# A change to a kernel

A Trainium2 kernel in raw Bass. Each change is traced through the code before it is run; then its result is given, and at the end why.

## The inputs

From the reference program:

~~~python
kernel_name = 'mk_lm_tower_d1_tok_ids1024_r4_fee1c9'
_drawn_inputs = setup_inputs
def setup_inputs(seed: int=0):
    np.random.seed(seed)
    _w = jnp.asarray
    def _rec_inputs():
        import jax
        import jax.numpy as jnp
        _rk = jax.random.key(seed)
        x = jax.random.randint(jax.random.fold_in(_rk, 1), (8, 256), 0, 31993, jnp.int32)
        return x
    x = _rec_inputs()
    def _L0_tok_setup():
        import jax, jax.numpy as jnp
        import numpy as np
        VOCAB_SIZE = 8000
        EMBED_DIM = 256
        def _trunc_normal(key, shape, lo=-3.0, hi=3.0):
            return jax.random.truncated_normal(key, lo, hi, shape, dtype=jnp.float32)
        key = jax.random.key(seed)
        k_x, k_w = jax.random.split(key)
        x = jax.random.randint(k_x, (4, 512), 0, VOCAB_SIZE, dtype=jnp.int64 if jax.config.read('jax_enable_x64') else jnp.int32)
        embeddings = _trunc_normal(k_w, (VOCAB_SIZE, EMBED_DIM))
        return {'x': x, 'embeddings': embeddings}
    _L0_tok_all = _L0_tok_setup()
    _L0_tok_in = {k: v for k, v in _L0_tok_all.items() if k in ('embeddings',)}
    del _L0_tok_all
    def _L0_attn_setup():
        import jax, jax.numpy as jnp
        import numpy as np
        N_HEADS = 16
        def _rotate_half(t):
            shp = t.shape
            t2 = t.reshape(*shp[:-1], shp[-1] // 2, 2)
            return jnp.stack((-t2[..., 1], t2[..., 0]), axis=-1).reshape(shp)
        key = jax.random.key(seed)
        k1, k2, k3 = jax.random.split(key, 3)
        B, N, D = (2, 512, 256)
        x = jax.random.normal(k1, (B, N, D), dtype=jnp.float32)
        w_qkv = jax.random.normal(k2, (D, 3 * D), dtype=jnp.float32) * D ** (-0.5)
        w_proj = jax.random.normal(k3, (D, D), dtype=jnp.float32) * D ** (-0.5)
        return {'x': x, 'w_qkv': w_qkv, 'w_proj': w_proj}
    _L0_attn_all = _L0_attn_setup()
    _L0_attn_in = {k: v for k, v in _L0_attn_all.items() if k in ('w_qkv', 'w_proj')}
    del _L0_attn_all
    def _L0_ffn_setup():
        import jax, jax.numpy as jnp
        import numpy as np
        B, S, H, E = (2, 2048, 256, 8)
        SCALE = 0.5
        key = jax.random.key(seed)
        k1, k2 = jax.random.split(key)
        x = jax.random.normal(k1, (B, S, H), dtype=jnp.float32)
        gate_w = jax.random.normal(k2, (E, H), dtype=jnp.float32) * 0.02
        coeff = SCALE * (1.0 + 0.05 * jnp.arange(E, dtype=jnp.float32))
        expert_w = coeff[:, None, None] * jnp.eye(H, dtype=jnp.float32)
        return {'x': x, 'gate_w': gate_w, 'expert_w': expert_w}
    _L0_ffn_all = _L0_ffn_setup()
    _L0_ffn_in = {k: v for k, v in _L0_ffn_all.items() if k in ('gate_w', 'expert_w')}
    del _L0_ffn_all
    return {'x': x, 'L0_tok_embeddings': _L0_tok_in['embeddings'], 'L0_attn_w_qkv': _L0_attn_in['w_qkv'], 'L0_attn_w_proj': _L0_attn_in['w_proj'], 'L0_ffn_gate_w': _L0_ffn_in['gate_w'], 'L0_ffn_expert_w': _L0_ffn_in['expert_w']}
def setup_inputs(seed=0):
    import zlib
    import numpy as np
    out = dict(_drawn_inputs(seed))
    spreads = {}
    factors = {}
    for name, (base, spread) in spreads.items():
        noise = np.random.default_rng([zlib.crc32(name.encode()), seed]).standard_normal(out[name].shape)
        drawn = base * np.exp(spread * noise) if base else spread * noise
        out[name] = jnp.asarray(drawn.astype(out[name].dtype))
    for name, factor in factors.items():
        out[name] = (out[name] * factor).astype(out[name].dtype)
    return out
~~~

## The kernel

This version passes the check below. Parts that the changes do not touch are left out, as marked.

~~~python
from contextlib import ExitStack
import numpy as np
import concourse.bass as bass
from concourse import mybir
F32 = mybir.dt.float32
F32R = mybir.dt.float32r
I32 = mybir.dt.int32
U32 = mybir.dt.uint32
ALU = mybir.AluOpType
ACT = mybir.ActivationFunctionType
AX = mybir.AxisListType
P = 128
# ... lines 13 to 15 left out
N_EXP = 8
STACKS = 3
VALS = 3
ROUTED = 6
BLOCKS = ROUTED * 2 + N_EXP - 1
PAIRS = (BLOCKS + 1) // 2
REGION = (ROUTED * 2 + 1) * P
NOWHERE = 1 << 30
def rope_tables(n, hd):
# ... lines 25 to 29 left out
    both = np.stack([cos, sin], axis=1).astype(np.float32)
    return np.ascontiguousarray(both.reshape(n // P, P, 2, hd).transpose(1, 0, 2, 3))
def position_tables(n_rows):
# ... lines 33 to 35 left out
    flat = [e, e * REGION - 1, np.arange(ROUTED * 2) * P, (e[None, :] <= e[:, None]).reshape(-1), j,
            (j[:, None] * P + e[None, :] * REGION).reshape(-1), e * n_rows]
    flat = np.concatenate(flat)[None, :].repeat(P, 0)
    return np.ascontiguousarray(np.concatenate([flat, p + 1, p + P * np.arange(ROUTED * 2)[None, :]], 1).astype(np.float32))
def tower(nc, x, emb, w_qkv, w_proj, gate_w, expert_w, rope, ramp, out):
    NB, N, _ = out.shape
    V, D = emb.shape
    HD = rope.shape[3]
    NH = D // HD
    NT = N // P
    C = D // P
    GROUPS = NH // 4
    SCALE = float(HD) ** -0.5
    KS = 3 * HD
    KM = KS + 2
    assert NT == 2 and C == 2 and NH == 16 and HD == 16 and NB % 2 == 0
    with ExitStack() as ctx:
# ... lines 53 to 56 left out
        def sem(name):
            return ctx.enter_context(nc.semaphore(name))
        rope_sb = sb("rope_sb", [P, NT, 2, HD])
        tables = sb("tables", [P, ramp.shape[1]])
        at = np.cumsum([0, N_EXP, N_EXP, ROUTED * NT, N_EXP * N_EXP, BLOCKS, BLOCKS * N_EXP, N_EXP, 1, ROUTED * NT])
        ramp_sb, tab_start, tab_full, tab_lower, tab_block, tab_row, tab_column, tab_next, tab_ids = [
            tables[:, int(a):int(z)] for a, z in zip(at, at[1:])]
# ... lines 64 to 76 left out
        ids = sb("ids", [P, NB * NT], I32)
        h0 = sb("h0", [P, NB * NT, D])
# ... lines 79 to 85 left out
        ROW = 2 * D + 4
        with ExitStack() as late:
            def over(name, shape, dt=F32):
                return late.enter_context(nc.sbuf_tensor(name, shape, dt))
            blank = over("blank", [P, ROW])
            blank_at = over("blank_at", [P, N_EXP], U32)
            n_rows = over("n_rows", [P, N_EXP])
            fuller = over("fuller", [P, N_EXP, ROUTED * NT])
# ... lines 94 to 107 left out
            block_column = over("block_column", [P, BLOCKS], I32)
            result = [over(f"result{i}", [P, 2, D]) for i in range(2)]
            res = over("res", [P, NT, D])
        rope_a = sb("rope_a", [P, NT, 2 * NH, HD])
        rope_b = sb("rope_b", [P, NT, 2 * NH, HD])
        qk = sb("qk", [P, NT, 4, HD, 8])
        parts = sb("parts", [P, 2, 4, N], F32R)
        Q_LOW, Q_HIGH, K_HIGH, K_LOW = range(4)
        with nc.sbuf_tensor("ew_raw", [P, C, N_EXP * D], F32) as ew_raw:
            pass
        late_stacks = sb("late_stacks", [P, 8, 2, N], F32R)
        stacks = [sb(f"stacks{i}", [P, 8, 2, N], F32R) for i in range(2)] + [late_stacks]
        vals = [sb(f"vals{i}", [P, NT, NH, STRIP]) for i in range(VALS)]
        block_high = [stacks[0][:, 2 * i, :, :].rearrange("p j n -> p (j n)") for i in range(2)]
        block_low = [stacks[0][:, 2 * i + 1, :, :].rearrange("p j n -> p (j n)") for i in range(2)]
# ... lines 123 to 130 left out
        o_rs = sb("o_rs", [P, NT, NH])
        o_n = sb("o_n", [P, NT, NH, HD])
# ... lines 133 to 145 left out
        ends = [tab_start] + [sb(f"ends{b}", [P, N_EXP])[:, :] for b in range(ROUTED)]
        row_no = sb("row_no", [P, NT])
        row_at = sb("row_at", [P, ROUTED, NT], U32)
# ... lines 149 to 156 left out
        wide_raw = ew_raw[:, :, :].rearrange("p c n -> p (c n)")
        fetched = [[wide_raw[:, (2 * i + j) * ROW:(2 * i + j + 1) * ROW] for j in range(2)] for i in range(3)]
        sorted_rows = nc.dram_tensor("sorted_rows", [N_EXP * REGION, ROW], F32, kind="Internal").ap()
# ... lines 160 to 169 left out
        ids_in, rope_in, wp_in, ew_in, gw_in = map(sem, "ids_in rope_in wp_in ew_in gw_in".split())
        wqkv_in = [sem(f"wqkv_in{c}") for c in range(C)]
        gathered = [sem(f"gathered{b}") for b in range(NB)]
        h_zero, filled, pool_filled, ident_ok, identr_ok = map(sem, "h_zero filled pool_filled ident_ok identr_ok".split())
        wqkv_h_ok, wqkv_l_ok, wp_h_ok, wp_l_ok = map(sem, "wqkv_h_ok wqkv_l_ok wp_h_ok wp_l_ok".split())
        ew_h_ok, ew_l_ok, gw_h_ok, gw_l_ok = map(sem, "ew_h_ok ew_l_ok gw_h_ok gw_l_ok".split())
        f_stats, f_moments, f_var, f_rstd, f_normed = map(sem, "f_stats f_moments f_var f_rstd f_normed".split())
        xt_ps, xh_ok, xl_ok, v_ps, v_ok, qk_ps = map(sem, "xt_ps xh_ok xl_ok v_ps v_ok qk_ps".split())
        roped, rotated, qkt_ps, qkh_ok, qkl_ok, ones_ok = map(
            sem, "roped rotated qkt_ps qkh_ok qkl_ok ones_ok".split())
        ones_in = sem("ones_in")
        stack_in = sem("stack_in")
        s_ps, max_ok, mh_ok, ml_ok, mt_ps, mt_ok = map(sem, "s_ps max_ok mh_ok ml_ok mt_ps mt_ok".split())
        m_in = [sem("m_in0"), sem("m_in1")]
        t_ps, exp_ok, o_ps, o_ok = map(sem, "t_ps exp_ok o_ps o_ok".split())
        ot_ps, ors_ok, on_ok, ont_ps, oh_ok, ol_ok, proj_ps, h1_ok = map(
            sem, "ot_ps ors_ok on_ok ont_ps oh_ok ol_ok proj_ps h1_ok".split())
        g_stats, g_moments, g_var, g_rstd, g_normed, base_ok = map(
            sem, "g_stats g_moments g_var g_rstd g_normed base_ok".split())
        yt_ps, yh_ok, yl_ok, gate_ps, gate_ok, gatet_ps, score_ok, top_ok, at_ok, mask_ok = map(
            sem, "yt_ps yh_ok yl_ok gate_ps gate_ok gatet_ps score_ok top_ok at_ok mask_ok".split())
        exp_ps, acc_ok, res_ok, out_ok = map(sem, "expert_ps acc_ok res_ok out_ok".split())
        upper_ok, every_ok, blank_ok, row_ids_ok = map(sem, "upper_ok every_ok blank_ok row_ids_ok".split())
        place_ps, place_ok, placed_ok, ends_ok, row_no_ok, row_at_ok = map(
            sem, "place_ps place_ok placed_ok ends_ok row_no_ok row_at_ok".split())
        blank_at_ok, plan_ok, blanks_out = map(sem, "blank_at_ok plan_ok blanks_out".split())
        rows_out = [sem("rows_out0"), sem("rows_out1")]
        block_in = [sem(f"block_in{i}") for i in range(3)]
        bt_ps, bh_ok, bl_ok, block_ps, block_ok = map(sem, "bt_ps bh_ok bl_ok block_ps block_ok".split())
        routed_out = [sem("routed_out0"), sem("routed_out1")]
        SLOTS = 16
        VISITS = 8
        UNITS = 8
        FRONT = dict(stats=-8, norm=-6, x=-5, x_low=-4, qk0=-3, qk1=-1, rotate0=-2, rotate1=0, t0=1, low0=2, t1=3, low1=4, v=5)
        EARLY = dict(stats=-8, norm=-6, x=-5, x_low=-4, qk0=-3, qk1=-2, rotate0=-2, rotate1=-1, t0=0, low0=1, t1=1, low1=2, v=3)
        SECOND = dict(stats=-13, norm=-13, x=-12, x_low=-11, qk0=-10, qk1=-9, rotate0=-9, rotate1=-8, t0=-6, low0=-5, t1=-5,
# ... lines 206 to 211 stand in the diff
            return k < 4
        def front(k, what):
# ... lines 214 to 220 stand in the diff
            return 0 <= b + k < NB
        def steps(step):
            for b in range(-3, NB + 2):
                step(b, b % 2)
        def front_bank(k, t):
            return e_bank if early(k) and t == 1 else f_bank
        def first(b):
            return b == -2
        def second(b):
            return b == -1
        def score_pair(b, v):
            return t_pair if b == 0 and v % 2 else s_pair
        def maxima_slot(b):
            return 9 if b < 3 else 11
        def place(h):
            return 64 * (h % 2), h // 2
        def head(h):
            return 8 * (h % 2) + h // 2
        expert_banks = [e_bank, f_bank] + s_bank
        turn_bank = [f_bank, e_bank]
# ... lines 241 to 249 stand in the diff
        def fetches(m):
            return sum(16 * len(blocks_of(i)) for i in range(m % 3, m + 1, 3))
# ... lines 252 to 261 stand in the diff
            if value > 0:
                engine.wait_ge(semaphore, value)
        block = ctx.enter_context(nc.Block())
        @block.sync
        def _(sp):
            sp.sem_inc(out_ok, 16)
            sp.dma_start(ids[:, :], x).then_inc(ids_in, 16)
            for c in range(C):
                sp.dma_start(wqkv_raw[:, c, :], w_qkv[c * P:(c + 1) * P, :]).then_inc(wqkv_in[c], 16)
            sp.dma_start(rope_sb[:, :, :, :], rope).then_inc(rope_in, 16)
            sp.dma_start(tables[:, :], ramp).then_inc(rope_in, 16)
            sp.dma_start(gw_raw[:, :, :], gate_w).then_inc(gw_in, 16)
# ... lines 274 to 280 stand in the diff
                    r = 64 * half + KS
                    sp.dma_start(stacks[b % STACKS][r:r + 2, 4 * u:4 * u + 4, 0, :].bitcast(F32),
                                 max_rows[8 * half:8 * half + 8, u, :].bitcast(F32)).then_inc(m_in[u], 16)
            def restack(b):
                wait(sp, qkl_ok, b * NT + NT)
# ... lines 286 to 299 stand in the diff
                    sp.wait_ge(blanks_out, 16 * N_EXP)
                    for i in range(2):
                        sp.wait_ge(rows_out[i], 16 * NT * ROUTED // 2)
                if m >= 3:
                    sp.wait_ge(routed_out[(m - 3) % 2], sent(m - 3))
                for j in blocks_of(m):
                    row = sp.value_load(block_row[0:1, j:j + 1], min_val=0, max_val=N_EXP * REGION - P)
                    sp.dma_start(fetched[m % 3][j % 2], sorted_rows[bass.ds(row, P), :]).then_inc(block_in[m % 3], 16)
            def store(b):
# ... lines 309 to 319 stand in the diff
                    maximum(b + 1, 0)
# ... lines 321 to 326 stand in the diff
            def ones_rows(i):
# ... lines 328 to 334 stand in the diff
            for m in (PAIRS - 2, PAIRS - 1):
                sp.wait_ge(routed_out[m % 2], sent(m))
        @block.gpsimd
        def _(pool):
            g = nc.gpsimd
            pool.sem_inc(res_ok, 1)
            g.memset(ident[:, :], 0.0).then_inc(pool_filled, 1)
            g.memset(neg_half[:, :], -0.5).then_inc(pool_filled, 1)
            pool.wait_ge(pool_filled, 2)
            g.affine_select(out=ident[:, :], in_=ident[:, :], compare_op=ALU.not_equal, fill=1.0, base=0,
                            pattern=[[-1, P]], channel_multiplier=1).then_inc(ident_ok, 1)
# ... lines 346 to 350 left out
                g.affine_select(out=upper[:, :], in_=upper[:, :], compare_op=ALU.is_ge, fill=0.0, base=0,
                                pattern=[[1, P]], channel_multiplier=-1).then_inc(upper_ok, 1)
            def number_rows(b):
                wait(pool, rows_out[b % 2], 16 * NT * (b // 2))
                g.tensor_scalar(row_ids[b % 2], tab_ids[:, b * NT:(b + 1) * NT].rearrange("p (t o) -> p t o", o=1)
                                .broadcast_to([P, NT, ROW - 2 * D]), 0.0, None, ALU.add).then_inc(row_ids_ok, 1)
            def send_rows(b):
                wait(pool, row_at_ok, b + 1)
                wait(pool, row_ids_ok, b + 1)
                wait(pool, base_ok, b + 1)
                for t in range(NT):
# ... lines 362 to 373 stand in the diff
            def send_results(m):
                wait(pool, block_ok, m + 1)
                for j in blocks_of(m):
                    g.indirect_dma_start(out.rearrange("b n d -> (b n) d"),
                                         bass.IndirectOffsetOnAxis(ap=fetched[m % 3][j % 2][:, 2 * D:2 * D + 1].bitcast(U32), axis=0),
                                         result[m % 2][:, j % 2, :], None, bounds_check=NB * N - 1,
                                         oob_is_err=False).then_inc(routed_out[m % 2], 16)
            def gather(b):
                for j in range(b * NT, (b + 1) * NT):
                    pool.wait_ge(h_zero, b + 1)
                    g.indirect_dma_start(h0[:, j, :], None, emb, bass.IndirectOffsetOnAxis(ap=ids[:, j:j + 1], axis=0),
# ... lines 385 to 406 left out
            def finish(b):
                wait(pool, acc_ok, (b - ROUTED) * 16 + 17)
                wait(pool, out_ok, (b - ROUTED) * 16 + 16)
                g.tensor_tensor(res[:, :, :], acc[:, 0, :, :], acc[:, 1, :, :], ALU.add).then_inc(res_ok, 1)
            def expert_weights(ks):
                for k in ks:
                    pool.wait_ge(ew_h_ok, k + 1)
                    w = slice(k % 4 * 2 * D, (k % 4 + 1) * 2 * D)
                    g.tensor_tensor(ew_l[:, k // 4, w], ew_raw[:, k // 4, w], ew_h[:, k // 4, w].bitcast(F32),
                                    ALU.subtract).then_inc(ew_l_ok, 1)
# ... lines 417 to 420 left out
            def step(b, p):
                for s in range(SLOTS):
                    g_at = SLOTS * b + s
# ... lines 424 to 426 left out
                    for k in batches(front, "stats", g_at):
                        f_rs_of(k)
                    for k in batches(post, "stats", g_at):
                        g_rs_of(k)
                    for k in batches(post, "g_norm", g_at):
                        residuals(k)
                    for k in range(ROUTED):
                        if g_at == place_at(k):
                            number_rows(k)
                            send_rows(k)
                            if k == ROUTED - 1:
                                send_blanks()
# ... lines 439 to 445 stand in the diff
                    if s == 6 and b == -2:
                        gather(2)
                        gather(3)
                    if s == 6 and b in (-1, 0):
                        gather(2 * b + 6)
# ... lines 451 to 458 stand in the diff
            gather(1)
            steps(step)
        @block.tensor
        def _(pe):
            mm = nc.tensor.matmul
            tr = nc.tensor.transpose
            def product(o, xh, xl, wh, wl):
                n = 0
                for c in range(C):
                    for a, w in ((xh, wh), (xl, wh), (xh, wl)):
                        m = mm(o, a(c), w(c), start=(n == 0), stop=(n == 3 * C - 1))
# ... lines 470 to 509 left out
            def scores_wait(b, v, half):
                if v == 0:
                    wait(pe, stack_in, b * 160 + 160)
                done = 2 * v - 2 if b == 0 else b * NH + 2 * v
                wait(pe, max_ok, done - half)
            def scores_tile(b, v, half, t):
                r, pair = place(2 * v + half)
                m = mm(score_pair(b, v)[:, half, t * N:(t + 1) * N], stacks[b % STACKS][r:r + KS, pair, 0, t * P:(t + 1) * P],
                       stacks[b % STACKS][r:r + KS, pair, 1, :], start=True, stop=True)
                if t == NT - 1:
                    m.then_inc(s_ps, 1)
            def max_transpose(b, u):
                wait(pe, o_ok, (b - 1) * GROUPS + (4 if u else 1 if maxima_slot(b) == 9 else 2))
                wait(pe, ml_ok, b * 2 + u + 1)
                for t in range(NT):
                    m = tr(o_bank[0:16, N + t * P:N + (t + 1) * P].bitcast(F32R),
                           max_parts[:, u, t, :, :, :].rearrange("p i a j -> p (i a j)"), ident_r[:, :])
                m.then_inc(mt_ps, 1)
            def t_scores_wait(b, v, half):
                if v == 0 and b == 0:
                    pe.wait_ge(ones_in, 64)
                    pe.wait_ge(wp_l_ok, 1)
                    pe.wait_ge(gw_l_ok, 1)
                    pe.wait_ge(max_ok, NH)
                if v == 0 and b == 2:
                    pe.wait_ge(ones_in, 96)
                if v % 4 == 0:
                    wait(pe, m_in[v // 4], b * 32 + 32)
                wait(pe, exp_ok, b * NH + 2 * v + half - 1)
            def t_scores_tile(b, v, half, c):
                r, pair = place(2 * v + half)
                m = mm(t_pair[:, half, c * N:(c + 1) * N], stacks[b % STACKS][r:r + KM, pair, 1, c * P:(c + 1) * P],
                       stacks[b % STACKS][r:r + KM, pair, 0, :], start=True, stop=True)
                if c == NT - 1:
                    m.then_inc(t_ps, 1)
            def visit(b, v):
                for half in range(2):
                    if here(b, 0):
                        t_scores_wait(b, v, half)
                    if here(b, 1):
# ... lines 550 to 562 left out
            def outputs(b, g):
                wait(pe, exp_ok, b * NH + 4 * g + 4)
# ... lines 565 to 574 left out
            def o_transpose(b, t):
# ... lines 576 to 578 left out
                elif not last(b):
# ... lines 580 to 583 left out
            def on_transpose(b):
                wait(pe, on_ok, b * NT + NT)
                for c in range(C):
                    for t in range(NT):
                        k = (c * NT + t) * P
                        m = tr(m_bank[:, k:k + P],
                               o_n[:, t, c * NH // C:(c + 1) * NH // C, :].rearrange("p h d -> p (h d)"), ident[:, :])
# ... lines 591 to 604 left out
            def gate(b, p):
# ... lines 606 to 618 left out
            def experts(b, p, n):
                banks, k = expert_banks, b - ROUTED
                u, t = n // NT, n % NT
                if k == 0 and n == 0:
                    wait(pe, block_ok, PAIRS)
# ... lines 624 to 628 left out
            def count_places(b):
                p = b % 2
                if b == 0:
                    pe.wait_ge(upper_ok, 1)
                    pe.wait_ge(every_ok, 1)
                    wait(pe, qkl_ok, 4 * NT)
                wait(pe, row_at_ok, b)
                wait(pe, mask_ok, b * NT + NT)
                mm(e_bank[:, 0:N_EXP], upper[:, :], mask[:, p, 0, :], start=True, stop=True)
                mm(e_bank[:, N_EXP:2 * N_EXP], upper[:, :], mask[:, p, 1, :], start=True, stop=False)
                mm(e_bank[:, N_EXP:2 * N_EXP], every[:, :], mask[:, p, 0, :], start=False, stop=True)
# ... lines 640 to 646 stand in the diff
                    wait(pe, v_ok, NB)
                if m == 1:
                    wait(pe, row_at_ok, ROUTED)
                for j in blocks_of(m):
                    for c in range(C):
                        k = (j % 2 * C + c) * P
                        i = tr(turn_bank[m % 2][:, k:k + P], fetched[m % 3][j % 2][:, c * P:(c + 1) * P], ident[:, :])
                i.then_inc(bt_ps, 1)
            def block_products(m):
                if m == 0:
                    pe.wait_ge(ew_l_ok, 8)
                    wait(pe, max_ok, NB * NH)
# ... lines 659 to 665 stand in the diff
                                lambda c: ew_h[:, c, bass.ds(w, D)], lambda c: ew_l[:, c, bass.ds(w, D)])
                i.then_inc(block_ps, 1)
            def step(b, p):
                for s in range(SLOTS):
                    g_at = SLOTS * b + s
                    if s % 2 == 0:
                        visit(b, s // 2)
                    if here(b, 0) and s == 3:
                        max_transpose(b, 1)
                    if here(b, 1) and s == maxima_slot(b + 1):
                        max_transpose(b + 1, 0)
                    for k in batches(post, "o1", g_at):
                        if not last(k):
# ... lines 679 to 681 left out
                    for k in batches(post, "proj", g_at):
                        if last(k):
# ... lines 684 to 686 left out
                    for k in batches(post, "gate", g_at):
                        gate(k, k % 2)
                    for k in batches(post, "gate_t", g_at):
# ... lines 690 to 696 left out
                        for k in batches(front, f"t{t}", g_at):
                            qk_transpose(k, t)
                    for k in batches(front, "v", g_at):
                        project_v(k)
                    if here(b, -1) and s == 1:
                        outputs(b - 1, 3)
                    if here(b, 0) and s in (5, 9, 13):
                        outputs(b, (s - 5) // 4)
                    for k in range(ROUTED):
                        if g_at == place_at(k):
                            count_places(k)
# ... lines 708 to 714 stand in the diff
                    for k in batches(post, "o0", g_at):
                        o_transpose(k, 0)
                        if last(k):
                            o_transpose(k, 1)
                    for k in batches(post, "proj", g_at):
                        if not last(k):
                            out_project(k)
            pe.wait_ge(ident_ok, 1)
            pe.wait_ge(identr_ok, 1)
            pe.wait_ge(filled, VALS)
            steps(step)
        @block.scalar
        def _(act):
# ... lines 728 to 732 left out
            def values(b):
                wait(act, v_ps, b + 1)
                copy(vals[b % VALS][:, :, :, 0:HD], f_bank[:, :].rearrange("p (t h d) -> p t h d", t=NT, h=NH)).then_inc(v_ok, 1)
# ... lines 736 to 743 left out
            def exp(b, v):
                if v % 2 == 0:
                    wait(act, o_ps, b * GROUPS + v // 2 - 1)
                for half in range(2):
                    wait(act, t_ps, b * NH + 2 * v + half + 1)
# ... lines 749 to 761 left out
            def block_top(m):
                n = len(blocks_of(m)) * D
# ... lines 764 to 769 left out
            def expert_weights(k):
                if k == 0:
                    act.wait_ge(ew_in, 16)
                w = slice(k % 4 * 2 * D, (k % 4 + 1) * 2 * D)
                copy(ew_h[:, k // 4, w], ew_raw[:, k // 4, w]).then_inc(ew_h_ok, 1)
            def step(b, p):
                for s in range(SLOTS):
                    g_at = SLOTS * b + s
# ... lines 778 to 789 left out
                    for t in range(NT):
                        for k in batches(front, f"t{t}", g_at):
                            qk_high(k, t)
                    for k in batches(front, "v", g_at):
                        values(k)
                    if here(b, 1) and s == maxima_slot(b + 1):
                        max_row(b + 1, 0)
                    for k in batches(post, "y", g_at):
                        y_high(k, k % 2)
                    for k in batches(post, "gate", g_at):
                        gate_row(k)
# ... lines 801 to 808 stand in the diff
                        act.wait_ge(gw_in, 16)
                        copy(gw_parts[:, :, 0, :], gw_raw[:, :, :]).then_inc(gw_h_ok, 1)
            for c in range(C):
                act.wait_ge(wqkv_in[c], 16)
                copy(wqkv_h[:, c, :], wqkv_raw[:, c, :]).then_inc(wqkv_h_ok, 1)
            act.wait_ge(filled, VALS)
            steps(step)
        @block.vector
        def _(dve):
            v = nc.vector
            def norm_stats(b, src, st, mv, stats, moments):
                for t in range(NT):
                    v.bn_stats(st[:, t, :], src(t)).then_inc(stats, 1)
                for t in range(NT):
                    wait(dve, stats, b * NT + t + 1)
# ... lines 824 to 837 left out
            def rotate(b, t):
# ... lines 839 to 841 left out
                src = front_bank(b, t)[:, :].rearrange("p (h d) -> p h d", d=HD)
                cos = rope_sb[:, t, 0:1, :].broadcast_to([P, 2 * NH, HD])
                v.tensor_tensor(rope_a[:, t, :, :], src, cos, ALU.mult).then_inc(roped, 1)
                swap = front_bank(b, t)[:, :].rearrange("p (h i two) -> p h i two", two=2, i=HD // 2)[:, :, :, ::-1]
                sin = rope_sb[:, t, 1:2, :].broadcast_to([P, 2 * NH, HD]).rearrange("p h (i two) -> p h i two", two=2)
# ... lines 847 to 854 left out
            def maximum(b, k):
                for half in (1, 0):
                    wait(dve, s_ps, b * NH + 2 * k + 2 - half)
# ... lines 858 to 860 left out
            def max_split(b, u):
                wait(dve, max_ok, b * NH + 8 * u + 8)
# ... lines 863 to 867 left out
            def o_norm(b, t):
                wait(dve, ot_ps, b * NT + t + 1)
                o = strips_bank(b, t)[:, :].rearrange("p (h s) -> p h s", s=STRIP)
                v.reciprocal(o_rs[:, t, :], o[:, :, HD]).then_inc(ors_ok, 1)
                wait(dve, ors_ok, b * NT + t + 1)
                v.tensor_tensor(o_n[:, t, :, :], o[:, :, 0:HD],
                                o_rs[:, t, :].rearrange("p (h o) -> p h o", o=1).broadcast_to([P, NH, HD]),
                                ALU.mult).then_inc(on_ok, 1)
            def o_low(b):
# ... lines 877 to 880 left out
            def residual(b):
# ... lines 882 to 896 left out
            def y_low(b, p):
# ... lines 898 to 901 left out
            def choose(b, p):
                wait(dve, gatet_ps, b + 1)
                both = m_bank[:, N:N + NT * 2 * N_EXP].rearrange("p (t a e) -> p t e a", t=NT, a=2)
                v.tensor_reduce(score[:, :, :], both, AX.X, ALU.add).then_inc(score_ok, 1)
# ... lines 906 to 929 left out
            def plan_blocks():
# ... lines 931 to 935 left out
                wait(dve, ends_ok, ROUTED)
                v.tensor_scalar(blank_at[:, :], ends[ROUTED], tab_next, None, ALU.add).then_inc(blank_at_ok, 1)
                v.tensor_tensor(n_rows[:, :], ends[ROUTED], tab_start, ALU.subtract).then_inc(plan_ok, 1)
                dve.wait_ge(plan_ok, 1)
                v.tensor_tensor(fuller[:, :, :], per_expert(n_rows[:, :], ROUTED * NT),
                                tab_full.rearrange("p (o k) -> p o k", o=1).broadcast_to([P, N_EXP, ROUTED * NT]),
                                ALU.is_gt).then_inc(plan_ok, 1)
                dve.wait_ge(plan_ok, 2)
                v.tensor_reduce(n_blocks[:, :], fuller[:, :, :], AX.X, ALU.add).then_inc(plan_ok, 1)
                dve.wait_ge(plan_ok, 3)
                v.tensor_tensor(lower[:, :, :], tab_lower.rearrange("p (a e) -> p a e", e=N_EXP),
                                n_blocks[:, :].rearrange("p (o e) -> p o e", o=1).broadcast_to([P, N_EXP, N_EXP]),
                                ALU.mult).then_inc(plan_ok, 1)
                dve.wait_ge(plan_ok, 4)
                v.tensor_reduce(block_end[:, :], lower[:, :, :], AX.X, ALU.add).then_inc(plan_ok, 1)
                dve.wait_ge(plan_ok, 5)
                v.tensor_tensor(block_start[:, :], block_end[:, :], n_blocks[:, :], ALU.subtract).then_inc(plan_ok, 1)
                v.tensor_tensor(ended[:, :, :], per_block(block_end[:, :]), block_no, ALU.is_le).then_inc(plan_ok, 1)
                dve.wait_ge(plan_ok, 6)
                v.tensor_tensor(begun[:, :, :], per_block(block_start[:, :]), block_no, ALU.is_le).then_inc(plan_ok, 1)
                v.tensor_scalar(shift[:, :], block_start[:, :], -float(P), n_rows[:, 0:1], ALU.mult, ALU.subtract).then_inc(plan_ok, 1)
                dve.wait_ge(plan_ok, 8)
                v.tensor_tensor(owner[:, :, :], begun[:, :, :], ended[:, :, :], ALU.subtract).then_inc(plan_ok, 1)
                dve.wait_ge(plan_ok, 9)
                v.tensor_tensor(first_row[:, :, :], tab_row.rearrange("p (j e) -> p j e", e=N_EXP), per_block(shift[:, :]),
                                ALU.add).then_inc(plan_ok, 1)
                dve.wait_ge(plan_ok, 11)
                v.tensor_tensor(owned_row[:, :, :], first_row[:, :, :], owner[:, :, :], ALU.mult).then_inc(plan_ok, 1)
                v.tensor_tensor(owned_column[:, :, :], owner[:, :, :], per_block(tab_column), ALU.mult).then_inc(plan_ok, 1)
                dve.wait_ge(plan_ok, 12)
                v.tensor_reduce(row_sum[:, :], owned_row[:, :, :], AX.X, ALU.add).then_inc(plan_ok, 1)
                dve.wait_ge(plan_ok, 14)
                v.tensor_scalar(block_row[:, :], row_sum[:, :], n_rows[:, 0:1], None, ALU.add).then_inc(plan_ok, 1)
                v.tensor_reduce(column_sum[:, :], owned_column[:, :, :], AX.X, ALU.add).then_inc(plan_ok, 1)
                dve.wait_ge(plan_ok, 16)
                v.tensor_copy(block_column[:, :], column_sum[:, :]).then_inc(plan_ok, 1)
            def block_rest(m):
                n = len(blocks_of(m)) * D
# ... lines 974 to 977 left out
            def block_result(m):
                n = len(blocks_of(m))
# ... lines 980 to 982 left out
                both = wide_raw[:, 2 * (m % 3) * ROW:2 * (m % 3 + 1) * ROW].rearrange("p (j r) -> p j r", j=2)
                v.tensor_tensor(result[m % 2][:, 0:n, :], s_bank[m % 2][:, 0:n * D].rearrange("p (j d) -> p j d", d=D),
                                both[:, 0:n, D:2 * D], ALU.add).then_inc(block_ok, 1)
            def select(b, p, n):
                banks, k = expert_banks, b - ROUTED
# ... lines 988 to 1010 left out
            def proj_weights_low():
                dve.wait_ge(wp_h_ok, 1)
                weights_low(wp_l[:, :, :], wp_raw, wp_h[:, :, :], wp_l_ok)
            def step(b, p):
                for s in range(SLOTS):
                    g_at = SLOTS * b + s
                    if here(b, 1) and s % 2:
                        maximum(b + 1, s // 2)
                        if s == 7:
                            max_split(b + 1, 0)
# ... lines 1021 to 1027 stand in the diff
                    if here(b, -2) and not routed(b - 2) and s > 0 and unit_in(b, s - 1) is not None:
                        select(b - 2, p, unit_in(b, s - 1))
                    for k in batches(front, "stats", g_at):
                        f_norm_a(k)
                        if k == 0:
                            qkv_weights_low()
                    for k in batches(front, "norm", g_at):
                        f_norm_b(k)
                    for k in batches(front, "x_low", g_at):
                        x_low(k)
                    if b == -2 and s == 5:
                        proj_weights_low()
                    for t in range(NT):
                        for k in batches(front, f"rotate{t}", g_at):
                            rotate(k, t)
                    for t in range(NT):
                        for k in batches(front, f"low{t}", g_at):
                            qk_low(k, t)
                    for t in range(NT):
                        for k in batches(post, f"norm{t}", g_at):
                            o_norm(k, t)
                    for k in batches(post, "o_low", g_at):
# ... lines 1050 to 1056 stand in the diff
                    for k in batches(post, "choose", g_at):
                        choose(k, k % 2)
                    for k in range(ROUTED):
                        if g_at == place_at(k):
                            find_rows(k)
                            if k == ROUTED - 1:
                                plan_blocks()
# ... lines 1064 to 1070 stand in the diff
                v.memset(h0[:, b * NT:(b + 1) * NT, :], 0.0).then_inc(h_zero, 1)
            v.memset(ones[:, :], 1.0).then_inc(ones_ok, 1)
            dve.wait_ge(ident_ok, 1)
            v.tensor_copy(ident_r[:, :], ident[:, :]).then_inc(identr_ok, 1)
            for i in range(VALS):
                v.memset(vals[i][:, :, :, HD:STRIP], 0.0).then_inc(h_zero, 1)
            dve.wait_ge(h_zero, NB + VALS)
            for i in range(VALS):
                v.memset(vals[i][:, :, :, HD:HD + 1], 1.0).then_inc(filled, 1)
            steps(step)
def kernel(x, L0_tok_embeddings, L0_attn_w_qkv, L0_attn_w_proj, L0_ffn_gate_w, L0_ffn_expert_w):
# ... lines 1082 to 1087 left out
    arrays = {
# ... lines 1089 to 1093 left out
        "expert_w": rows(np.asarray(L0_ffn_expert_w).transpose(2, 0, 1).reshape(d, -1)),
# ... lines 1095 to 1104 left out
~~~

## The check

Each version is built for the chip and then run in the instruction-level simulator with its race detector on. The run must end, and the outputs must be finite and agree with the reference within bounds. A version can fail by a data race, a semaphore race, a deadlock, NaN or inf, wrong values, a read of memory that it has not written, or a refusal by the build. The simulator fills memory that was never written with NaN and refuses most reads of bytes that still belong to an earlier tile.

## Change 1, to the kernel above

~~~diff
--- before.py
+++ after.py
@@ -206,6 +206,7 @@
                       low1=-4, v=-3)
         POST = dict(o0=2, o1=4, norm0=3, norm1=5, on=6, o_low=7, proj=8, residual=9, stats=10, g_norm=11,
                     y=12, y_low=13, gate=14, gate_t=15, choose=15)
+        QUICK = dict(POST, o_low=6, proj=7, residual=8, stats=8, g_norm=9, y=10, y_low=10, gate=11, gate_t=12, choose=12)
         LAST = dict(o0=2, o1=2, norm0=3, norm1=3, on=4, o_low=5, proj=6, residual=7, stats=7, g_norm=8,
                     y=9, y_low=10, gate=11, gate_t=12, choose=12)
         def early(k):
@@ -214,7 +215,7 @@
             table = SECOND if k == 1 else EARLY if early(k) else FRONT
             return SLOTS * (k - 2) + table[what]
         def post(k, what):
-            return SLOTS * (k + 1) + (LAST if last(k) else POST)[what]
+            return SLOTS * (k + 1) + (LAST if last(k) else QUICK if k == ROUTED - 1 else POST)[what]
         def batches(when, what, g):
             return [k for k in range(NB) if when(k, what) == g]
         def here(b, k):
@@ -241,9 +242,12 @@
         def routed(b):
             return b < ROUTED
         def place_at(b):
-            return SLOTS * (b + 2) + 2
+            return SLOTS * (b + 1) + 13 if b == ROUTED - 1 else SLOTS * (b + 2) + 2
+        TURNS = (5, 7, 9, 11, 13, 15, 16, 17, 18, 19, 20)
         def turn_at(m):
-            return SLOTS * (NB - 1) + 11 + m
+            return SLOTS * (NB - 1) + TURNS[m]
+        def product_at(m):
+            return turn_at(m + 1)
         PLAN = 17
         def blocks_of(m):
             return range(2 * m, min(2 * m + 2, BLOCKS))
@@ -252,10 +256,12 @@
         def sent(m):
             return sum(16 * len(blocks_of(i)) for i in range(m % 2, m + 1, 2))
         def unit_in(b, s):
-            slots = tuple(range(6, 14)) if b == NB else tuple(range(0, NH, 2))
+            slots = tuple(range(4, 12)) if b == NB else tuple(range(0, NH, 2))
             return slots.index(s) if s in slots else None
         def last(b):
             return b == NB - 1
+        def tight(b):
+            return b in (ROUTED - 1, NB - 1)
         def strips_bank(b, t):
             return t_bank[0] if last(b) and t == 1 else m_bank
         def wait(engine, semaphore, value):
@@ -274,7 +280,6 @@
             for b in range(2):
                 sp.wait_ge(gathered[b], 16 * NT)
             sp.dma_start(wp_raw, w_proj.rearrange("(c p) n -> p c n", p=P)).then_inc(wp_in, 16)
-            sp.dma_start(ew_raw[:, :, :], expert_w).then_inc(ew_in, 16)
             def maximum(b, u):
                 wait(sp, mt_ok, b * 2 + u + 1)
                 for half in range(2):
@@ -286,14 +291,19 @@
                 wait(sp, t_ps, (b - STACKS) * NH + NH)
                 for half in range(2):
                     r = 64 * half
-                    both = stacks[b % STACKS][r:r + HD, :, :, :].bitcast(F32)
+                    both = stacks[b % STACKS][r:r + KS:3, :, :, :].bitcast(F32)
                     sp.dma_start(both.rearrange("d j k n -> d j (k n)"),
                                  parts[:, half, Q_HIGH:K_HIGH + 1, :].bitcast(F32)).then_inc(stack_in, 16)
                     for i, (q_part, k_part) in enumerate(((Q_LOW, K_HIGH), (Q_HIGH, K_LOW))):
                         for k, part in enumerate((q_part, k_part)):
-                            at = r + (i + 1) * HD
-                            sp.dma_start(stacks[b % STACKS][at:at + HD, :, k, :].bitcast(F32),
+                            sp.dma_start(stacks[b % STACKS][r + i + 1:r + KS:3, :, k, :].bitcast(F32),
                                          parts[:, half, part, :].bitcast(F32)).then_inc(stack_in, 16)
+            def send_blanks():
+                sp.wait_ge(blank_ok, 2)
+                sp.wait_ge(blank_at_ok, 1)
+                for e in range(N_EXP // 2, N_EXP):
+                    row = sp.value_load(blank_at[0:1, e:e + 1], min_val=0, max_val=N_EXP * REGION - P)
+                    sp.dma_start(sorted_rows[bass.ds(row, P), :], blank[:, :]).then_inc(blanks_out, 16)
             def fetch(m):
                 if m == 0:
                     sp.wait_ge(plan_ok, PLAN)
@@ -309,11 +319,11 @@
                 wait(sp, res_ok, b - ROUTED + 2)
                 sp.dma_start(out[b].rearrange("(t p) d -> p t d", p=P), res[:, :, :]).then_inc(out_ok, 16)
             def step(b, p):
+                if b == NB - 2:
+                    wait(sp, t_ps, b * NH)
+                    sp.dma_start(ew_raw[:, :, :], expert_w).then_inc(ew_in, 16)
                 if here(b, 0):
                     maximum(b, 1)
-                if b == 0:
-                    sp.wait_ge(ew_l_ok, 8)
-                    ones_rows(2)
                 if here(b, 2):
                     restack(b + 2)
                 if here(b, 1):
@@ -321,6 +331,8 @@
                 if b == NB - 1:
                     for m in range(PAIRS):
                         fetch(m)
+                if b == NB - 2:
+                    send_blanks()
                 if here(b, -2) and not routed(b - 2):
                     store(b - 2)
             sp.wait_ge(ones_ok, 1)
@@ -328,7 +340,7 @@
                 for half in range(2):
                     r = 64 * half + KS
                     sp.dma_start(stacks[i][r:r + 2, :, 1, :].bitcast(F32), ones[:, :]).then_inc(ones_in, 16)
-            for i in range(2):
+            for i in range(STACKS):
                 ones_rows(i)
             steps(step)
             sp.wait_ge(out_ok, 16 * (NB - ROUTED + 1))
@@ -362,12 +374,13 @@
                     g.indirect_dma_start(sorted_rows, bass.IndirectOffsetOnAxis(ap=row_at[:, b, t:t + 1], axis=0),
                                          rows[b % 2][:, t, :], None, bounds_check=N_EXP * REGION - 1,
                                          oob_is_err=False).then_inc(rows_out[b % 2], 16)
-            def send_blanks():
+            def make_blank():
                 g.memset(blank[:, 0:2 * D], 0.0).then_inc(blank_ok, 1)
                 g.memset(blank[:, 2 * D:ROW].bitcast(I32), NOWHERE).then_inc(blank_ok, 1)
+            def send_blanks():
                 pool.wait_ge(blank_ok, 2)
                 pool.wait_ge(blank_at_ok, 1)
-                for e in range(N_EXP):
+                for e in range(N_EXP // 2):
                     g.indirect_dma_start(sorted_rows, bass.IndirectOffsetOnAxis(ap=blank_at[:, e:e + 1], axis=0),
                                          blank[:, :], None, bounds_check=N_EXP * REGION - 1,
                                          oob_is_err=False).then_inc(blanks_out, 16)
@@ -439,7 +452,7 @@
                     if s == 0 and here(b, -3) and not routed(b - 3):
                         finish(b - 3)
                     for m in range(PAIRS):
-                        if g_at == turn_at(m) + 1:
+                        if g_at == product_at(m):
                             send_results(m)
                     if s == 8 and b == -1:
                         upper_triangle()
@@ -451,8 +464,10 @@
                         gather(2 * b + 7)
                     if s == 6 and b == -1:
                         gate_weights()
-                    if s % 2 and b == -1:
-                        expert_weights([s // 2])
+                    if b == NB - 2 and s >= 8:
+                        expert_weights([s - 8])
+                    if b == NB - 2 and s == 0:
+                        make_blank()
                 if b == NB + 1:
                     finish(b - 2)
             gather(0)
@@ -640,7 +655,12 @@
                 for t in range(NT):
                     m = mm(e_bank[:, 2 * N_EXP:3 * N_EXP], every[:, :], mask[:, p, t, :], start=(t == 0), stop=(t == NT - 1))
                 m.then_inc(place_ps, 1)
+            columns = {}
             def turn_blocks(m):
+                if m == 0:
+                    pe.wait_ge(plan_ok, PLAN)
+                for j in blocks_of(m):
+                    columns[j] = pe.value_load(block_column[0:1, j:j + 1], min_val=0, max_val=(N_EXP - 1) * D)
                 wait(pe, block_in[m % 3], fetches(m))
                 wait(pe, bl_ok, m - 1)
                 if m == 0:
@@ -659,7 +679,7 @@
                 wait(pe, bl_ok, m + 1)
                 wait(pe, block_ok, m - 1)
                 for j in blocks_of(m):
-                    w = pe.value_load(block_column[0:1, j:j + 1], min_val=0, max_val=(N_EXP - 1) * D)
+                    w = columns.pop(j)
                     i = product(s_bank[m % 2][:, j % 2 * D:(j % 2 + 1) * D],
                                 lambda c: block_high[m % 2][:, (j % 2 * C + c) * P:(j % 2 * C + c + 1) * P],
                                 lambda c: block_low[m % 2][:, (j % 2 * C + c) * P:(j % 2 * C + c + 1) * P],
@@ -708,7 +728,8 @@
                     for m in range(PAIRS):
                         if g_at == turn_at(m):
                             turn_blocks(m)
-                        if g_at == turn_at(m) + 1:
+                    for m in range(PAIRS):
+                        if g_at == product_at(m):
                             block_products(m)
                     if here(b, -2) and not routed(b - 2) and unit_in(b, s) is not None:
                         experts(b - 2, p, unit_in(b, s))
@@ -801,8 +822,8 @@
                     for m in range(PAIRS):
                         if g_at == turn_at(m):
                             block_top(m)
-                    if second(b) and s % 2:
-                        expert_weights(s // 2)
+                    if b == NB - 2 and s >= 8:
+                        expert_weights(s - 8)
                     if first(b) and s == 4:
                         act.wait_ge(wp_in, 16)
                         copy(wp_h[:, :, :], wp_raw).then_inc(wp_h_ok, 1)
@@ -1021,7 +1042,7 @@
                     if here(b, 0) and s == 0:
                         max_split(b, 1)
                     for k in batches(post, "stats", g_at):
-                        if not last(k):
+                        if not tight(k):
                             g_norm_a(k)
                     for k in batches(post, "g_norm", g_at):
                         g_norm_b(k)
@@ -1050,7 +1071,7 @@
                         o_low(k)
                     for k in batches(post, "residual", g_at):
                         residual(k)
-                        if last(k):
+                        if tight(k):
                             g_norm_a(k)
                     for k in batches(post, "y_low", g_at):
                         y_low(k, k % 2)
@@ -1064,7 +1085,7 @@
                     for m in range(PAIRS):
                         if g_at == turn_at(m):
                             block_rest(m)
-                        if g_at == turn_at(m) + 1:
+                        if g_at == product_at(m):
                             block_result(m)
             dve.sem_inc(acc_ok, 1)
             for b in range(NB):
~~~

### Trace

Step 1. Hunks in order.
- QUICK table, and `post` picks it for batch 5.
- `place_at(5)`, `TURNS`, `product_at`: new slots for planning, block transposes and block products.
- `unit_in` for b == NB starts at slot 4. `tight` is added.
- SP: the early `ew_raw` load is dropped.
- SP `restack`: the stacks get partition-interleaved rows. SP gains its own `send_blanks` for experts 4..7.
- SP `step`: `ew_raw` is loaded at b = 6 after `t_ps`. The block `sp.wait_ge(ew_l_ok, 8); ones_rows(2)` at b = 0 goes.
- SP prologue: `for i in range(STACKS)` issues the ones rows of all three stacks.
- Pool: `make_blank` split off, blanks for experts 0..3, `send_results` at `product_at`, expert weights at b = 6, slots 8..15.
- PE: `block_column` registers are loaded in `turn_blocks` and popped in `block_products`.
- ACT: expert weights at b = 6. DVE: `tight`, and `block_result` at `product_at`.

Step 2. Numbers: NB = 8, ROUTED = 6, BLOCKS = 19, PAIRS = 10. `TURNS` has 11 entries, so `product_at(9)` = `turn_at(10)` = 112 + 20 = 132, a slot of b = 8, which `range(-3, 10)` reaches. `turn_at(0)` = 117, `product_at(0)` = 119 = `turn_at(1)`. At 119 PE turns pair 1, then multiplies pair 0. The index range closes.

Step 3. Are QUICK and `place_at(5)` in order? For batch 5, choose is at 96 + 12 = 108 and place at 96 + 13 = 109. Place of batch 4 is at 98. Residual and stats are both at 104, and `tight(5)` puts `g_norm_a` after `residual`. The later g_norm is at 105. That is consistent.

Step 4. Is the interleaved restack right? KS = 48. `r:r+48:3` gives rows r, r+3 .. r+45, 16 rows; `r+1:` gives r+1 .. r+46; `r+2:` gives r+2 .. r+47. All 48 rows are written once, for k = 0 and k = 1 alike, so the contraction is only permuted. The partition step is in dim 0 of a DMA pattern; PE still reads `r:r+KS` with step one. Ones rows r+48 and r+49 are untouched. It closes.

Step 5. The ones rows. The prologue now runs `ones_rows(0)`, `(1)`, `(2)`. Each sends two DMAs, `then_inc(ones_in, 16)`, so six DMAs and 96 increments are issued with no wait in between. PE waits at v = 0, b = 0:
`pe.wait_ge(ones_in, 64)`.
Does 64 name the first four DMAs? Before the change, `ones_rows(2)` followed `maximum(0, 1)` on SP, which waits `mt_ok` 2. That needs PE's `max_transpose(0, 1)` at b = 0, s = 3, and PE is then already past `visit(0, 0)` and its wait for 64. So only four DMAs could feed that wait, and 96 was a separate, later wait (`b == 2`).
Now all six are in flight together. The Trainium skill's DMA page says that completion is not FIFO per issuing engine, and that two DMAs in flight sharing one semaphore let a later one's engine completions fill the count. Here 64 can be made up with increments from the `stacks[2]` DMAs. Then `t_scores_tile(0, ...)` reads rows 48..49 of `stacks[0][:, pair, 1, :]`.
Does another wait close it? SP has none on `ones_in` in the shown lines. `m_in` belongs to other DMAs, and `stack_in` too. PE's other waits there (`wp_l_ok`, `gw_l_ok`, `max_ok`) come from computing engines. Nothing orders the third pair of DMAs after the wait. This is a fault on every schedule of the program, as a wait that different increments can meet.

Step 6. Does the late `ew_raw` load respect the stack it aliases? `late_stacks` takes 8·2·256·4 = 16384 bytes, as does `ew_raw`, which was freed before it. `stacks[2]` serves batches 2 and 5. SP waits `t_ps` for 6·16 = 96, all of batch 5's transposed scores; PE matmuls complete in order, so the earlier scores are done. `restack(7)` uses stack 1. The load is ordered.

Step 7. Who waits for the readers of `ew_raw` before `fetch` overwrites it? The removed block held SP's only `ew_l_ok` wait. Pool's subtraction k runs at b = 6, s = 8 + k. `send_blanks` and `send_rows(5)` run at g = 109, s = 13, ahead of `expert_weights([5])` in that slot. So `blanks_out` and `rows_out` say nothing about k = 5, 6, 7.
`fetch(2)` writes columns 4·516 = 2064 up to 3096. Subtraction k = 5 reads 2560..3071, k = 6 reads 3072..3583. `fetch(2)` has no `routed_out` wait, since m < 3. The `maximum(7, 1)` ahead of it waits on PE's slot-3 transpose, while PE's `ew_l_ok` wait is in `block_products(0)` at slot 7. ACT's own reads are ordered by ACT's order through `mt_ok`, but Pool's are not by any printed line. This is a second fault, a data race late in the kernel.

Step 8. `make_blank` at g = 96. `blank` overlays the start of `rope_a`. The last `rotate(7, 1)` is at 80 on DVE. Pool's `send_rows(3)` at 82 waited `row_at_ok` 4, which DVE produces after it. Ordered. `blank_ok` reaches 2 before SP's blanks, and `blank_at[0, e]` is guarded by `blank_at_ok`.

Step 9. Blanks: four from Pool, four from SP, all add to `blanks_out`, and the wait is for the total 128, so mixing does no harm. SP's row comes from partition 0, and the bound N_EXP·REGION − P keeps it inside.

Step 10. PE's `columns`: `turn_blocks(0)` waits `plan_ok` 17 before any `value_load`. At most two pairs are live, four registers, and each is popped once. It closes. ACT's `expert_weights(0)` keeps `act.wait_ge(ew_in, 16)`, and the load is issued at the start of SP's b = 6, so no cycle appears.

Step 11. Weighing. Two ordering faults remain. The `ones_in` wait of 64 with 96 increments outstanding is met first, at b = 0, and it is a semaphore wait met by different increments. The `ew_raw` overwrite comes at b = 7. Values would probably be right in most timings, so a race report is the expected failure, of the semaphore kind first.

Verdict before the run: it fails with a semaphore race (chance of passing: 6 in 100).

### Result

The version failed with a semaphore race.

~~~text
SemaphoreRace: PE (I-1088) waits for semaphore $145 ones_in >= 64, which can be met by SP (I-63) (incremented it to 16), SP (I-64) (incremented it to 32), SP (I-65) (incremented it to 48), SP (I-66) (incremented it to 64) and also by SP (I-65) (incremented it to 48), SP (I-66) (incremented it to 64), SP (I-67) (incremented it to 80), SP (I-68) (incremented it to 96): on hardware the wait may pass after either.
~~~

## Trying a fix

Step 5 found the semaphore race: I-63 to I-66 are the ones rows of stacks 0 and 1, I-67 and I-68 those of stack 2, against PE's `ones_in` 64. PE must count all 96. Step 7's missing `ew_l_ok` wait before `fetch` is mended too.

~~~diff
--- before.py
+++ after.py
@@ -308,4 +308,5 @@
                 if m == 0:
                     sp.wait_ge(plan_ok, PLAN)
+                    sp.wait_ge(ew_l_ok, 8)
                     sp.wait_ge(blanks_out, 16 * N_EXP)
                     for i in range(2):
@@ -543,5 +544,5 @@
             def t_scores_wait(b, v, half):
                 if v == 0 and b == 0:
-                    pe.wait_ge(ones_in, 64)
+                    pe.wait_ge(ones_in, 96)
                     pe.wait_ge(wp_l_ok, 1)
                     pe.wait_ge(gw_l_ok, 1)
~~~

All six prologue DMAs feed `ones_in`, so 96 needs every increment, and the later wait at b == 2 holds already. SP's new wait sits at b = 7, after `maximum(7, 1)`; Pool's eight subtractions belong to b = 6 and need nothing that SP issues later, so no cycle appears. The counts close. What remains open is the new QUICK timetable and the earlier block slots, whose bank waits partly lie in left-out lines and which the first race may have hidden. Chance of passing: 77 in 100.

The patched version stopped with an error in the simulator.

~~~text
RuntimeError: Attempt to update semaphore #199 blanks_out but it's being used by a software dma
~~~

### A second try, on top of the first

The run shows that the first fault is gone: no race on `ones_in` is reported, and another fault that it hid now shows. The message says that #199 `blanks_out` is in use by a software DMA when something else tries to update it. Change 1 split the blanks: Pool's `send_blanks` sends experts 0..3 by `indirect_dma_start`, a software DMA, and SP's new `send_blanks` sends 4..7 by `sp.dma_start`, a hardware one, and both end in `.then_inc(blanks_out, 16)`. Step 9 weighed only the total of 128, not the two kinds of DMA. SP's line set it off. A repair can give SP's four blanks a semaphore of their own, and `fetch(0)` then waits for 64 on each. The split between the engines then stays. The printed lines show no other semaphore shared in this way.

~~~diff
--- before.py
+++ after.py
@@ -193,5 +193,5 @@
         place_ps, place_ok, placed_ok, ends_ok, row_no_ok, row_at_ok = map(
             sem, "place_ps place_ok placed_ok ends_ok row_no_ok row_at_ok".split())
-        blank_at_ok, plan_ok, blanks_out = map(sem, "blank_at_ok plan_ok blanks_out".split())
+        blank_at_ok, plan_ok, blanks_out, sp_blanks_out = map(sem, "blank_at_ok plan_ok blanks_out sp_blanks_out".split())
         rows_out = [sem("rows_out0"), sem("rows_out1")]
         block_in = [sem(f"block_in{i}") for i in range(3)]
@@ -304,10 +304,11 @@
                 for e in range(N_EXP // 2, N_EXP):
                     row = sp.value_load(blank_at[0:1, e:e + 1], min_val=0, max_val=N_EXP * REGION - P)
-                    sp.dma_start(sorted_rows[bass.ds(row, P), :], blank[:, :]).then_inc(blanks_out, 16)
+                    sp.dma_start(sorted_rows[bass.ds(row, P), :], blank[:, :]).then_inc(sp_blanks_out, 16)
             def fetch(m):
                 if m == 0:
                     sp.wait_ge(plan_ok, PLAN)
                     sp.wait_ge(ew_l_ok, 8)
-                    sp.wait_ge(blanks_out, 16 * N_EXP)
+                    sp.wait_ge(blanks_out, 16 * (N_EXP // 2))
+                    sp.wait_ge(sp_blanks_out, 16 * (N_EXP - N_EXP // 2))
                     for i in range(2):
                         sp.wait_ge(rows_out[i], 16 * NT * ROUTED // 2)
~~~

Each semaphore now takes increments from one kind of DMA: four from Pool and four from SP, 64 apiece, and `fetch(0)` waits for both totals, so every blank still lands before the first block is read. The patch adds one semaphore. The run stopped around the planning slots, so the later block turns, products and stores have not been reached; a fault in their new order could still show. Chance of passing: 80 in 100.

The patched version passed the check.

The run confirms that no race on `ones_in` and no clash on `blanks_out` remains; the patched version was not run on a chip. The patch removes the race on `ones_in` and the clash that the simulator refused; whether a chip would go wrong on that clash is not shown. The message of the clash names neither engine and no slot, so that SP's line set it off, around the planning slots, is read from the code and the diff. With the patch, batch 0 waits for the ones rows of `stacks[2]` too. The b = 2 wait for 96 stays, redundant. No run tested the `ew_l_ok` wait alone, so the need for it is not proven.

## Why change 1 failed

A wait for a count is sound while every increment that it did not count is ordered after the wait, or after the increments that it counted. The Trainium skill's DMA page gives the reason: completion is not FIFO per issuing engine, and DMAs sharing one semaphore can fill each other's count.

The passing kernel kept its partial count sound because `ones_rows(2)` came after `maximum(0, 1)`, whose `mt_ok` wait needs PE's `max_transpose(0, 1)`, and PE had passed its `ones_in` wait by then.

The first try's run showed a second rule, one of the simulator: it refuses an update of another kind, here SP's hardware DMA, to a semaphore that a software DMA is using, and a wait for the full total does not lift that. Before change 1 all eight blanks were Pool's, so a single kind of DMA fed `blanks_out`.

The trace in hindsight. The verdict before the run was right, and step 5 decided it.

Step 9 was wrong that mixing the two engines' blanks on `blanks_out` does no harm: the simulator stopped there once the first fault was gone, and the patched version gives SP's blanks their own semaphore.

Step 7's second fault was reported by no run. Its column ranges recount: `fetch(2)` covers 2064 to 3095, against reads of 2560 to 3071 (k = 5) and from 3072 (k = 6). It also meets k = 4, at 2048 to 2559, while k = 7, from 3584, lies beyond every `fetched` slot. The patched version orders all of these by the `ew_l_ok` wait in `fetch(0)`. Steps 7 and 8 lean partly on left-out lines, for who raises `mt_ok` and `row_at_ok`.

To carry over. When DMAs on a shared semaphore are moved earlier, recount every wait on it against all increments that can now be outstanding; a partial count is sound only while the increments that it leaves out are ordered after the wait, or after the increments that it counts. When DMAs are moved to another engine, check also that their semaphore is not one that software DMAs use.
